# A change to a kernel

A Trainium2 kernel in raw Bass. Each change is traced through the code before it is run; then its result is given, and at the end why.

## The inputs

From the reference program:

~~~python
kernel_name = 'mk_seq_preln_d2_jaxref_r8_7814f9'
~~~

The reference program's inputs, by name, type and shape:

~~~text
L0_attn_x: float32 [8, 512, 128]
L0_attn_w: float32 [384, 128]
L0_attn_w_out: float32 [128, 128]
L0_ffn_router_w: float32 [8, 128]
L0_ffn_w1: float32 [8, 128, 512]
L0_ffn_b1: float32 [8, 512]
L0_ffn_w2: float32 [8, 512, 128]
L0_ffn_b2: float32 [8, 128]
L1_attn_w_attn: float32 [128, 144]
L1_attn_w_proj: float32 [128, 128]
L1_ffn_w_freq_real: float32 [128, 128]
L1_ffn_w_freq_imag: float32 [128, 128]
L1_ffn_bias: float32 [128]
~~~

## The kernel

This version passes the check below. Parts that the changes do not touch are left out, as marked.

~~~python
from collections import namedtuple
from contextlib import ExitStack
import concourse.bass as bass
from concourse import mybir
F32 = mybir.dt.float32
BF16 = mybir.dt.bfloat16
U32 = mybir.dt.uint32
I32 = mybir.dt.int32
ALU = mybir.AluOpType
ACT = mybir.ActivationFunctionType
AX = mybir.AxisListType
P = 128
HEADS = 16
# ... lines 14 to 16 left out
PARTS = 3
class Signal:
    START = 1
    def __init__(self, sem, per, step=1):
        self.sem, self.per, self.step = sem, per, step
    def at(self, turn, nth):
        return turn * (self.per * self.step) + (nth * self.step + self.START)
    def total(self, raised):
        return raised + self.START
def build(nc, x_in, w_qkv, w_out, router_w, w1, b1, w2, b2, w_attn, w_proj, wf_re, wf_im, f_bias,
          consts, out, layout):
    B, T, D = x_in.shape
    E, _, H = w1.shape
    NT = T // P
    L = D // HEADS
    CAP = max(1, int(T * 2.0 / E) + 1)
    HC = H // P
    SCALE = float(L) ** -0.5
# ... lines 35 to 41 stand in the diff
        def sb(name, shape, dt=F32):
            return ctx.enter_context(nc.sbuf_tensor(name, shape, dt))
        made = []
        def signal(name, per=1, step=1):
            made.append(Signal(ctx.enter_context(nc.semaphore(name)), per, step))
            return made[-1]
        def psum(name, banks):
            return ctx.enter_context(nc.psum_tensor(name, [P, 512 * banks], F32))
        bank = {i: psum(f"bank{i}", 1) for i in (0, 1, 2, 7)}
        wide, wide2 = psum("wide", 2), psum("wide2", 2)
        bank[5], bank[6] = wide2[:, 0:512], wide2[:, 512:1024]
        x_sb = sb("x_sb", [P, B, NT, D])
        cst = sb("cst", [P, layout["width"]])
        def const(name):
            a, n = layout[name]
            return cst[:, a:a + n]
# ... lines 58 to 71 left out
        r_raw = sb("r_raw", [E, D])
        w1_sb = sb("w1_sb", [P, E, H])
        w2_sb = sb("w2_sb", [P, E, HC, D])
        b1_raw = sb("b1_raw", [E * HC, P])
        b1T = sb("b1T", [P, E * HC])
        b2rep = sb("b2rep", [P, E, D])
        wa_sb = sb("wa_sb", [P, D + 2 * L])
        wp_sb = sb("wp_sb", [P, D])
        wf_sb = sb("wf_sb", [P, 2, D])
        fb_sb = sb("fb_sb", [P, D])
        a12 = sb("a12", [P, 2, D])
# ... lines 83 to 89 stand in the diff
        sd = sb("sd", [P, B, NT])
        rstd = sb("rstd", [P, B, NT])
        shift1 = sb("shift1", [P, B, NT])
        xln = sb("xln", [P, NT, D])
        xT = sb("xT", [P, T])
# ... lines 95 to 101 left out
        def scratch(name, shape, dt=F32):
            return stage[0].enter_context(nc.sbuf_tensor(name, shape, dt))
# ... lines 104 to 106 left out
        s_c = signal("consts_loaded", 1, 16)
# ... lines 108 to 112 left out
        s_zero = signal("unused_rows_zeroed")
# ... lines 114 to 123 left out
        def x_loads(sp, i):
            for b in range(i * B // 2, (i + 1) * B // 2):
                sp.dma_start(x_sb[:, b], x_in[b].rearrange("(k p) d -> p k d", p=P)).then_inc(s_x[i].sem, 16)
        def prep_sync(sp):
            x_loads(sp, 0)
            sp.dma_start(cst[:, :], consts).then_inc(s_c.sem, 16)
# ... lines 130 to 134 left out
            ):
                sp.dma_start(dst, src).then_inc(s_we.sem, 16)
            sp.dma_start(b2rep[:, :, :], b2.rearrange("(a e) d -> a e d", a=1).broadcast_to([P, E, D])).then_inc(s_we.sem, 16)
# ... lines 138 to 151 left out
        def prep_pe(pe):
            pe.wait_ge(s_started, LIN)
            pe.wait_ge(s_c.sem, s_c.total(16))
# ... lines 155 to 165 left out
            nc.tensor.matmul(bank[2][:, D:2 * D], re, dft_ns, start=False, stop=True).then_inc(s_prep_t.sem, 1)
            pe.wait_ge(s_prep_v.sem, s_prep_v.total(4))
            nc.tensor.matmul(bank[5][:, 0:D], a12[:, 0, :], dft_c, start=True, stop=False)
            nc.tensor.matmul(bank[5][:, 0:D], a12[:, 1, :], dft_ns, start=False, stop=True).then_inc(s_prep_t.sem, 1)
            pe.wait_ge(s_prep_v.sem, s_prep_v.total(6))
            nc.tensor.matmul(bank[7][:, 0:E], center, rT, start=True, stop=True).then_inc(s_prep_t.sem, 1)
        def prep_pe_logits(pe):
            pe.wait_ge(s_prep_v.sem, s_prep_v.total(8))
            nc.tensor.matmul(bank[7][:, E:2 * E], woT[:, :], rTc[:, :], start=True, stop=True).then_inc(s_prep_t.sem, 1)
        def prep_dve(dve):
            dve.wait_ge(s_c.sem, s_c.total(16))
            nc.vector.tensor_copy(ident_bf[:, :], ident).then_inc(s_idb.sem, 1)
            dve.wait_ge(s_prep_t.sem, s_prep_t.total(1))
            nc.vector.tensor_copy(wqT[:, 0:3 * D], bank[0][:, 0:3 * D]).then_inc(s_prep_v.sem, 1)
            nc.vector.tensor_copy(rT, bank[1][:, 0:E]).then_inc(s_prep_v.sem, 1)
            nc.vector.tensor_copy(b1T[:, :], bank[1][:, 64:64 + E * HC]).then_inc(s_prep_v.sem, 1)
            nc.vector.tensor_copy(a12[:, :, :].rearrange("p a d -> p (a d)"),
                                  bank[2][:, 0:2 * D]).then_inc(s_prep_v.sem, 1)
            nc.vector.tensor_copy(woT[:, :], bank[2][:, 2 * D:3 * D]).then_inc(s_prep_v.sem, 1)
            nc.vector.tensor_copy(b2T[:, :], bank[1][:, E:2 * E]).then_inc(s_prep_v.sem, 1)
            dve.wait_ge(s_prep_t.sem, s_prep_t.total(2))
            nc.vector.tensor_scalar(m_sb[:, :], bank[5][:, 0:D], 1.0 / D, None, ALU.mult).then_inc(s_prep_v.sem, 1)
            dve.wait_ge(s_prep_t.sem, s_prep_t.total(3))
            nc.vector.tensor_copy(rTc[:, :], bank[7][:, 0:E]).then_inc(s_prep_v.sem, 1)
        def prep_dve_logits(dve):
            dve.wait_ge(s_prep_t.sem, s_prep_t.total(4))
            nc.vector.tensor_copy(wor[:, :], bank[7][:, E:2 * E]).then_inc(s_prep_v.sem, 1)
# ... lines 193 to 232 left out
        A = lambda name, per=1: signal("lin_" + name, per)
# ... lines 234 to 264 left out
        def dve_lin_qmax(dve, b, par):
            dve.wait_ge(a_qv.sem, a_qv.at(b, NT))
            dve.wait_ge(a_qc.sem, a_qc.at(b, 0))
            nc.vector.tensor_reduce(qmax[:, :].rearrange("p (k h) -> p k h", h=HEADS), queries(par), AX.X, ALU.max).then_inc(a_qmax.sem, 1)
# ... lines 269 to 281 left out
        def dve_lin_prod(dve, b, k):
# ... lines 283 to 285 left out
            nc.vector.tensor_tensor(
                prod[:, k % 2, :].rearrange("p (h m l) -> p h m l", l=L, m=L),
                wide[:, :].rearrange("p (h m l) -> p h m l", l=L, m=L),
                qs[:, k, :].rearrange("p (h l) -> p h l", l=L).unsqueeze(2).broadcast_to([P, HEADS, L, L]), ALU.mult).then_inc(a_prod.sem, 1)
        def dve_lin_reduce(dve, b, k):
# ... lines 291 to 293 left out
            nc.vector.tensor_reduce(
                y_in[:, k, :], prod[:, k % 2, :].rearrange("p (hm l) -> p hm l", l=L), AX.X, ALU.add).then_inc(a_red.sem, 1)
        def dve_lin_state(dve, b):
            dve.wait_ge(a_stp.sem, a_stp.at(b, 1))
            dve.wait_ge(a_yTp.sem, a_yTp.at(b, 0))
            nc.vector.tensor_tensor(state[:, :, :], psS[:, 0:(NT - 1) * D].rearrange("p (k d) -> p k d", d=D),
                                    blockdiag.unsqueeze(1).broadcast_to([P, NT - 1, D]), ALU.mult).then_inc(a_st.sem, 1)
# ... lines 301 to 311 left out
        def dve_lin_turn(dve, b, par, tail=True, front=True):
# ... lines 313 to 352 left out
        def act_lin_xT(act, b):
            act.wait_ge(a_xTp.sem, a_xTp.at(b, 1))
            act.wait_ge(a_qkv.sem, a_qkv.at(b, 0))
            nc.scalar.activation(xT[:, :], psT[:, :], ACT.Copy).then_inc(a_xT.sem, 1)
        def act_lin_kx_qv(act, b, par, k, first=False):
# ... lines 358 to 365 left out
            nc.scalar.activation(qv[:, par, k, :], psq[:, D:3 * D + E], ACT.Copy).then_inc(a_qv.sem, 1)
# ... lines 367 to 370 left out
        def act_lin_qsT(act, b):
            act.wait_ge(a_qsTp.sem, a_qsTp.at(b, 1))
            act.wait_ge(a_yTp.sem, a_yTp.at(b, 0))
            nc.scalar.activation(tT[:, 0:(NT - 1) * P], psT[:, 0:(NT - 1) * P], ACT.Copy).then_inc(a_qsT.sem, 1)
        def act_lin_yT(act, b):
            act.wait_ge(a_yTp.sem, a_yTp.at(b, 1))
            act.wait_ge(a_lgp.sem, a_lgp.at(b, 0))
            nc.scalar.activation(yT[:, :], psY[:, :], ACT.Copy).then_inc(a_yT.sem, 1)
        def act_lin_turn(act, b, par, tail=True, front=True, ahead=True):
# ... lines 380 to 410 left out
        def pool_lin_shift(pool, b, par):
# ... lines 412 to 414 left out
            nc.gpsimd.tensor_tensor(q_sh[:, :, :].rearrange("p k (h l) -> p k h l", l=L), queries(par),
                                    qmax[:, :].rearrange("p (k h) -> p k h", h=HEADS).unsqueeze(3)
                                    .broadcast_to([P, NT, HEADS, L]), ALU.subtract).then_inc(a_qc.sem, 1)
        def pool_lin_logits(pool, b, par):
            pool.wait_ge(a_qv.sem, a_qv.at(b, NT))
            waits_end(pool)
            nc.gpsimd.tensor_tensor(lg[:, b], qv[:, par, :, 2 * D:2 * D + E],
                                    sd[:, b, :].unsqueeze(2).broadcast_to([P, NT, E]), ALU.mult).then_inc(a_lr.sem, 1)
# ... lines 423 to 427 left out
        def pool_lin_outer(pool, b, par, k, first=False):
# ... lines 429 to 440 left out
        def pool_lin_turn(pool, b, par, front=True):
# ... lines 442 to 477 left out
        def pe_lin_key_sums(pe, b, par, first=False):
# ... lines 479 to 534 left out
        def pe_lin_turn(pe, b, par, tail=True, front=True):
# ... lines 536 to 607 left out
        def route_dve(dve):
            nc.vector.scalar_tensor_tensor(out=shift1[:, :, :], in0=mv[:, :, :, 0], scalar=-1.0, in1=rstd[:, :, :],
                                           op0=ALU.mult, op1=ALU.mult).then_inc(s_shift.sem, 1)
            rows = lg[:, :, :, :].rearrange("p b k e -> p (b k) e")
# ... lines 612 to 616 left out
            nc.vector.tensor_reduce(rmax[:, :], rows, AX.X, ALU.max).then_inc(r_soft.sem, 1)
            dve.wait_ge(r_soft.sem, r_soft.total(MAX))
            nc.vector.tensor_tensor(rows, rows, spread(rmax[:, :]), ALU.subtract).then_inc(r_soft.sem, 1)
            dve.wait_ge(r_exp.sem, r_exp.total(1))
            nc.vector.tensor_reduce(rmax[:, :], rows, AX.X, ALU.add).then_inc(r_soft.sem, 1)
# ... lines 622 to 624 left out
            for j in range(NT // 2):
                nc.vector.tensor_tensor(sc[:, j].rearrange("p a b e -> p b a e"), lg[:, :, j::NT // 2, :],
                                        rmax[:, :].rearrange("p (b k) -> p b k", k=NT)[:, :, j::NT // 2].unsqueeze(3)
                                        .broadcast_to([P, B, 2, E]), ALU.mult).then_inc(r_soft.sem, 1)
# ... lines 629 to 685 left out
        def route_pool(pool):
            pool.wait_ge(a_x.sem, a_x.total(B))
            nc.gpsimd.iota(tokens[:, :], [[1, T]], base=0, channel_multiplier=0).then_inc(r_tok.sem, 1)
# ... lines 689 to 716 left out
        def route_sync(sp):
            for b in range(B):
                sp.wait_ge(r_xln.sem, r_xln.total((b + 1) * NT))
                sp.dma_start(of_sequence(xln_dram, b), rx[:, b]).then_inc(r_xd, 16)
        G = B // 2
        BY_PE = (5, 6, 7)
# ... lines 723 to 744 left out
        place = scratch("place", [P, len(BY_PE), T])
# ... lines 746 to 762 left out
        def moe_sync(sp):
            for b in BY_DMA:
                sp.wait_ge(a_x.sem, a_x.total(B))
                sp.dma_start(of_sequence(x_dram, b), x_sb[:, b]).then_inc(m_xw, 16)
            for b in BY_DMA:
                sp.wait_ge(m_sc[b], 16 * E)
                sp.dma_start(x_sb[:, b], of_sequence(x_dram, b)).then_inc(m_back[b], 16)
# ... lines 770 to 806 left out
        def dve_moe_gated(dve, e, half):
# ... lines 808 to 818 left out
            nc.vector.tensor_tensor(yg[:, e % 2, seqs, :], psYe[half][:, :].rearrange("p (b d) -> p b d", d=D),
                                    b2rep[:, e, :].unsqueeze(1).broadcast_to([P, G, D]), ALU.add).then_inc(m_yb, 1)
            dve.wait_ge(m_yb, 2 * e + half + 1)
            nc.vector.tensor_tensor(yg[:, e % 2, seqs, :], yg[:, e % 2, seqs, :],
                                    gate[:, seqs, e].unsqueeze(2).broadcast_to([P, G, D]), ALU.mult).then_inc(m_y, 1)
# ... lines 824 to 835 left out
        def dve_moe_last(dve, stage_no):
# ... lines 837 to 840 left out
            elif stage_no == LAST_HIDDEN:
                nc.vector.tensor_tensor(
                    hl_in[:, :, :, :].rearrange("p e c b -> p (e c) b"),
                    side[:, 0:E * HC * B].rearrange("p (n b) -> p n b", b=B),
                    b1T[:, :].unsqueeze(2).broadcast_to([P, E * HC, B]), ALU.add).then_inc(m_taken, 1)
            elif stage_no == LAST_OUTPUT:
                nc.vector.tensor_tensor(ylT[:, :, :].rearrange("p b e -> p e b"),
                                        side[:, 0:BE].rearrange("p (e b) -> p e b", b=B),
                                        b2T[:, :].unsqueeze(2).broadcast_to([P, E, B]), ALU.add).then_inc(m_taken, 1)
# ... lines 850 to 858 left out
        def dve_moe_stats(dve, n):
            if SEQ[n] in BY_PE:
                dve.wait_ge(m_taken, fill_no["scatter", E - 1, SEQ[n]])
            else:
                dve.wait_ge(m_done, BY_DMA.index(SEQ[n]) + 1)
# ... lines 864 to 919 left out
        def pe_moe_scatter(pe, e, b):
            pe.wait_ge(m_y, 2 * e + b // G + 1)
            pe.wait_ge(m_pl, len(BY_PE) * e + BY_PE.index(b) + 1)
# ... lines 923 to 992 left out
            for b in BY_PE:
                pe_moe_scatter(pe, E - 1, b)
        Q = lambda name, per=1, step=1: signal("mqa_" + name, per, step)
# ... lines 996 to 1012 stand in the diff
        q_mTp, q_mT, q_mrow = Q("max_T_psum"), Q("max_T"), Q("shift_rows", 1, 16)
        NX = NQ * NT * 2
        slots_of = [[(h, 1) for h in range(4)] if step % NT < 2 else [(0, 2), (2, 2)] for step in range(NQ * NT)]
        first_slot = [sum(map(len, slots_of[:step])) for step in range(NQ * NT + 1)]
        NS = first_slot[-1]
        assert NS % 3 == 0
        q_sp, q_p, q_pc = Q("scores_psum", NS), Q("exp", NS), Q("exp_causal", NX)
        q_av, q_o = Q("values_summed", NQ * NT), Q("o", NQ)
        q_oTp, q_rd, q_y = Q("o_back_psum", NT), Q("sum_inverse", NT), Q("y", NT)
        q_yTp, q_yT, q_prp, q_x = Q("yT_psum"), Q("yT"), Q("projected_psum"), Q("x_updated")
        new_stage()
        wq2 = scratch("wq2", [P, D])
        kv2 = scratch("kv2", [P, NT, 2 * L])
        kp = scratch("kp", [P, PARTS, NT, L], BF16)
        k_rest = scratch("k_rest", [P, NT, L])
# ... lines 1028 to 1035 stand in the diff
        pexp = scratch("pexp", [P, 4, 2, T])
        oT = scratch("oT", [P, 2, NQ, T])
        rd = scratch("rd", [P, 2, HEADS])
        y2 = scratch("y2", [P, NT, D])
        y2T = scratch("y2T", [P, T])
        mask_qk = scratch("mask_qk", [P, T])
# ... lines 1042 to 1048 stand in the diff
        STEPS = NQ * NT
# ... lines 1050 to 1056 stand in the diff
        LAST_TAIL = Tail({(0, "C"): 0, (1, "B"): 1, (2, "A"): 2, (2, "D"): 3}, {(0, "D"): 0, (1, "C"): 1, (2, "B"): 2, (3, "A"): 3},
# ... lines 1058 to 1065 stand in the diff
            spots = "CD" if s == SHIFT_STEP else "BDAC"
            usable = (2, 6)
            if RESIDUAL_STEP < s < STEPS - 1:
                usable += (1,)
# ... lines 1070 to 1076 stand in the diff
                    unit_bank.append(i)
                    unit_before.append(last_in.get(i, -1))
                    last_in[i] = u
                at_unit += n
        assert at_unit == NM and AHEAD == max_in[0, "A"].start
        LAST_IN_BANK = last_in
        LAST_AHEAD = max(u for u in range(AHEAD) if unit_bank[u] == 1)
        FIRST_LATE = max_in[KT_STEP + 1, "A"].start
        AFTER_TAIL = max_in[RESIDUAL_STEP + 1, "A"].start
        LAST_BEFORE_XT = max(u for u in range(FIRST_LATE) if unit_bank[u] == 0)
# ... lines 1087 to 1091 left out
        def dve_var_eps(dve, norm, lo, hi):
            dve.wait_ge(norm.mv.sem, norm.mv.total(hi))
            if norm is ln4:
                dve.wait_ge(q_xln.sem, q_xln.at(B, 0))
            nc.vector.tensor_scalar(sd[:, lo:hi, :], mv[:, lo:hi, :, 1], EPS, None, ALU.add).then_inc(ln_ve.sem, 1)
        def dve_inverse(dve, lo, hi, nth):
            dve.wait_ge(ln_sd.sem, ln_sd.total(nth))
            nc.vector.reciprocal(rstd[:, lo:hi, :], sd[:, lo:hi, :]).then_inc(ln_rstd.sem, 1)
            dve.wait_ge(ln_rstd.sem, ln_rstd.total(nth))
        def act_std(act, lo, hi, nth, preset=True):
# ... lines 1102 to 1104 left out
            nc.scalar.activation(sd[:, lo:hi, :], sd[:, lo:hi, :], ACT.Sqrt).then_inc(ln_sd.sem, 1)
# ... lines 1106 to 1119 left out
        def act_filter_xT(act, j):
# ... lines 1121 to 1123 left out
            nc.scalar.activation(fxT[:, j % 2, :], psFT[:, :], ACT.Copy).then_inc(f_xT.sem, 1)
# ... lines 1125 to 1131 left out
        def pe_filter_product(pe, j):
# ... lines 1133 to 1135 left out
            else:
                pe.wait_ge(q_mx.sem, q_mx.at(B, 0))
            for k in range(NT):
                ins = nc.tensor.matmul(psFY[j % 2][:, k * D:(k + 1) * D], fxT[:, j % 2, k * P:(k + 1) * P], m_sb[:, :],
# ... lines 1140 to 1146 stand in the diff
                if n:
                    dve.wait_ge(sig.sem, sig.at(b, n))
                if n % 2 == 0:
                    nc.vector.tensor_copy(part, whole if n == 0 else rest).then_inc(sig.sem, 1)
                else:
                    nc.vector.tensor_tensor(rest, whole if n == 1 else rest, part, ALU.subtract).then_inc(sig.sem, 1)
        def dve_k_parts(dve, b, ops=range(5)):
            dve.wait_ge(q_kv.sem, q_kv.at(b, 1))
            dve.wait_ge(q_kx.sem, q_kx.at(b, 0))
            split(dve, q_kpart, b, kv2[:, :, 0:L], k_rest[:, :, :], [kp[:, n] for n in range(PARTS)], ops)
# ... lines 1157 to 1163 stand in the diff
        def dve_v(dve, b, par):
            dve.wait_ge(q_kv.sem, q_kv.at(b, 1))
# ... lines 1166 to 1176 stand in the diff
                w = P * (k + 1)
                if n == 0:
                    dve.wait_ge(q_mpart.sem, q_mpart.at(b, 0))
                dve.wait_ge(q_smp.sem, q_smp.at(b, n + 1))
                if n >= 4:
                    dve.wait_ge(q_mx.sem, q_mx.at(b, n - 3))
                elif b:
                    dve.wait_ge(q_mx.sem, q_mx.at(b - 1, NM - 3 + n))
                for hh in range(nh):
                    at = slice(hh * w, hh * w + w)
# ... lines 1187 to 1189 left out
                ins.then_inc(q_mx.sem, 1)
        bank_in_turn = lambda n: bank[unit_bank[n]]
        bank_at_start = lambda n: psM4[n % len(psM4)]
        def dve_shift(dve, b):
            dve.wait_ge(q_mx.sem, q_mx.at(b, NM))
            dve.wait_ge(q_mTp.sem, q_mTp.at(b, 0))
            split(dve, q_mpart, b, mx[:, :, :], mx[:, :, :], [mp[:, :, n, :] for n in range(PARTS)])
        def dve_shift_T(dve, b):
            dve.wait_ge(q_mTp.sem, q_mTp.at(b, 1))
            dve.wait_ge(q_mrow.sem, q_mrow.at(b, 0))
            nc.vector.tensor_copy(mT[:, :], psA[:, :].bitcast(BF16)[0:PARTS * HEADS, 0:T]).then_inc(q_mT.sem, 1)
        def dve_divide(dve, b, k):
            dve.wait_ge(q_oTp.sem, q_oTp.at(b, k + 1))
            ps = psT[:, :].rearrange("p (h c) -> p h c", c=32)
            nc.vector.reciprocal(rd[:, k % 2, :], ps[:, :, L]).then_inc(q_rd.sem, 1)
# ... lines 1205 to 1216 left out
        def dve_turn(dve, b, tail=True, middle=True, front=True):
            for s in range(STEPS):
                for place in PLACES:
                    if tail and (s, place) == tail_of(b).residual:
                        dve_residual(dve, b - 1)
                    if middle and s == SHIFT_STEP and place == "A":
                        dve_shift(dve, b + 1)
                    if middle and s == SHIFT_STEP + 1 and place == "A":
                        dve_shift_T(dve, b + 1)
                    if middle and s < SHIFT_STEP:
                        dve_max(dve, b + 1, max_in[s, place], bank_in_turn)
                    elif front and s >= SHIFT_STEP:
# ... lines 1229 to 1236 stand in the diff
                    if front and s in Q_SPLIT_STEPS and place in "AC":
                        dve_q_parts(dve, b + 2, (2 * Q_SPLIT_STEPS.index(s) + "AC".index(place) + 1,))
                    if front and s == K_SPLIT_STEP:
                        dve_k_parts(dve, b + 2, {"A": (0,), "B": (1,), "C": (2, 3), "D": (4,)}[place])
                if front and s == SLOT_STEP:
                    dve_k_slots(dve, b + 2)
        def dve_ln3_shift(dve, lo, hi):
            nc.vector.scalar_tensor_tensor(out=shift1[:, lo:hi, :], in0=mv[:, lo:hi, :, 0], scalar=-1.0, in1=rstd[:, lo:hi, :],
                                           op0=ALU.mult, op1=ALU.mult).then_inc(s_shift.sem, 1)
        def mqa_dve(dve):
# ... lines 1247 to 1254 left out
            nc.vector.tensor_copy(wq2[:, :].rearrange("p (a l h) -> p a l h", a=2, l=L),
                                  wa_sb[:, 0:D].rearrange("p (a h l) -> p a l h", a=2, l=L)).then_inc(q_init.sem, 1)
            dve_moe_add(dve, last_scatter(SEQ[2]), SEQ[2])
            dve_moe_stats(dve, 2)
            dve_moe_stats(dve, 3)
            dve_moe_add_rest(dve, SEQ[4])
            dve_moe_stats(dve, 4)
# ... lines 1262 to 1269 stand in the diff
            nc.vector.memset(vx[:, :, :, L:L + 1], 1.0).then_inc(q_init.sem, 1)
            dve.wait_ge(q_init.sem, q_init.total(4))
            dve_v(dve, 0, 0)
            for n in range(5, B):
# ... lines 1274 to 1280 stand in the diff
            dve_max(dve, 0, range(PER_QUAD, 2 * PER_QUAD), bank_at_start)
            dve_q_parts(dve, 1)
            dve_k_parts(dve, 1)
            dve_k_slots(dve, 1)
            dve_max(dve, 0, range(2 * PER_QUAD, NM), bank_at_start)
            dve_shift(dve, 0)
            dve_shift_T(dve, 0)
            dve_max(dve, 1, range(AHEAD), bank_in_turn)
            for b in range(B):
                dve_turn(dve, b, tail=b > 0, middle=b + 1 < B, front=b + 2 < B)
# ... lines 1291 to 1323 left out
        def act_xT(act, b):
            act.wait_ge(q_xTp.sem, q_xTp.at(b, 1))
            act.wait_ge(q_kvp.sem, q_kvp.at(b, 0))
            nc.scalar.activation(xT[:, :], psA[:, :], ACT.Copy).then_inc(q_xT.sem, 1)
        def act_q_first_part(act, b):
            act.wait_ge(q_qp.sem, q_qp.at(b, 1))
            act.wait_ge(q_qpart.sem, q_qpart.at(b, 0))
            for half in range(2):
                act.wait_ge(q_row[half].sem, q_row[half].at(b, 0))
            nc.scalar.activation(qp[:, 0, :], psA[:, :], ACT.Copy).then_inc(q_qpart.sem, 1)
        def act_kv(act, b):
            act.wait_ge(q_kvp.sem, q_kvp.at(b, 1))
            act.wait_ge(q_kpart.sem, q_kpart.at(b, 0))
# ... lines 1337 to 1347 stand in the diff
                if parts is not None and i not in parts:
                    continue
                m = first_slot[step] + i
                act.wait_ge(q_sp.sem, q_sp.at(b, m + 1))
                act.wait_ge(q_av.sem, q_av.at(b, step - 1 if b or step else 0))
                nc.scalar.activation(pexp[:, (2 * step + h // 2) % 4, h % 2:h % 2 + nh, 0:w],
                                     psE[m % 3][:, 0:nh * w].rearrange("p (h t) -> p h t", h=nh),
                                     ACT.Exp, scale=SCALE).then_inc(q_p.sem, 1)
        def act_quad(act, b, qd):
            act.wait_ge(q_av.sem, q_av.at(b, (qd + 1) * NT))
            act.wait_ge(q_oTp.sem, q_oTp.at(b - 1 if b else 0, 0))
            nc.scalar.activation(oT[:, b % 2, qd, :], psO[:, :], ACT.Copy).then_inc(q_o.sem, 1)
        def act_yT(act, b):
            act.wait_ge(q_yTp.sem, q_yTp.at(b, 1))
            act.wait_ge(q_prp.sem, q_prp.at(b, 0))
            nc.scalar.activation(y2T[:, :], psT[:, :], ACT.Copy).then_inc(q_yT.sem, 1)
        def act_turn(act, b, tail=True, front=True):
            for s in range(STEPS):
# ... lines 1366 to 1378 left out
                if front and s in XLN_STEPS:
                    i = XLN_STEPS.index(s)
                    act_xln(act, b + 2, (2 * i, 2 * i + 1))
                if front and s == XT_STEP:
                    act_xT(act, b + 2)
                if front and s == Q_STEP:
                    act_q_first_part(act, b + 2)
# ... lines 1386 to 1392 stand in the diff
            act_xln(act, 0)
            act_xT(act, 0)
            for b in BY_DMA:
                act.wait_ge(m_back[b], 16)
# ... lines 1397 to 1403 stand in the diff
                act.wait_ge(q_kTp.sem, q_kTp.at(b, 1))
                nc.scalar.activation(kTm[0:QR, b, :], psA[:, :].bitcast(BF16)[0:QR, 0:T], ACT.Copy).then_inc(q_kTm.sem, 1)
                if b == 0:
# ... lines 1407 to 1418 left out
            act_filter_xT(act, B - 1)
        def q_rows(queue, b, half):
            if b >= QB:
# ... lines 1422 to 1436 stand in the diff
            sp_shift_rows(sp, 0)
            for b in range(B - 1):
                if b + 2 < B:
                    q_rows(sp, b + 2, 0)
                    q_rows(sp, b + 2, 1)
                sp_shift_rows(sp, b + 1)
        def pe_xT(pe, b, first=False):
            pe.wait_ge(q_xln.sem, q_xln.at(b, NT))
            if not first:
                pe.wait_ge(q_mx.sem, q_mx.at(b - 1, LAST_BEFORE_XT + 1))
            elif b:
                pe.wait_ge(q_kTm.sem, q_kTm.at(b, 0))
            for k in range(NT):
                ins = nc.tensor.transpose(psA[:, k * P:(k + 1) * P], xln[:, k, :], ident)
            ins.then_inc(q_xTp.sem, 1)
        def pe_q(pe, b):
            pe.wait_ge(q_xT.sem, q_xT.at(b, 1))
            pe.wait_ge(q_init.sem, q_init.total(1))
            nc.tensor.matmul(psA[:, :], wq2[:, :], xT[:, :], start=True, stop=True).then_inc(q_qp.sem, 1)
        def pe_kv(pe, b):
            pe.wait_ge(q_qpart.sem, q_qpart.at(b, 2))
            n = 2 * L
            for k in range(NT):
                ins = nc.tensor.matmul(psA[:, k * n:(k + 1) * n], xT[:, k * P:(k + 1) * P], wa_sb[:, D:D + n],
# ... lines 1461 to 1481 stand in the diff
                if before >= 0:
                    pe.wait_ge(q_mx.sem, q_mx.at(b, before + 1))
                elif i == 0:
                    pe.wait_ge(q_mT.sem, q_mT.at(b - 1, 1))
                else:
                    pe.wait_ge(q_mx.sem, q_mx.at(b - 1, NM if b == 1 else LAST_IN_BANK[i] + 1))
                if n >= AFTER_TAIL and i == 1:
# ... lines 1489 to 1500 stand in the diff
                pe.wait_ge(q_kTm.sem, q_kTm.at(b + 1, 1))
            for k in range(NT):
                ins = nc.tensor.transpose(psA[:, :].bitcast(BF16)[0:PARTS * HEADS, k * P:(k + 1) * P],
                                          mp[:, k].rearrange("p n h -> p (n h)"), ident_bf[:, :])
            ins.then_inc(q_mTp.sem, 1)
# ... lines 1506 to 1523 stand in the diff
            w = T - P * j
            pe.wait_ge(q_pc.sem, q_pc.at(b, 2 * step + 2))
            if j == 0:
                pe.wait_ge(q_v.sem, q_v.at(b, 1))
                pe.wait_ge(q_o.sem, q_o.at(b, qd))
            for g in range(4):
                ins = nc.tensor.matmul(psO[32 * g:32 * g + 32, j * P:T], vx[:, b % 2, j, :],
                                       pexp[:, (2 * step + g // 2) % 4, g % 2, 0:w], start=j == 0, stop=j == NT - 1)
            ins.then_inc(q_av.sem, 1)
        def pe_back(pe, b, k):
# ... lines 1534 to 1536 left out
            else:
                pe.wait_ge(q_mx.sem, q_mx.at(B, 0) if b + 2 >= B else q_mx.at(b + 2, LAST_AHEAD + 1))
# ... lines 1539 to 1553 left out
        def pe_turn(pe, b, tail=True, middle=True, front=True):
            for s in range(STEPS):
                for place in PLACES:
# ... lines 1557 to 1586 left out
                    if front and (s, place) == (KT_STEP, "B"):
                        pe_kT(pe, b + 2)
        def mqa_pe(pe):
# ... lines 1590 to 1594 left out
            pe.wait_ge(q_init.sem, q_init.total(4))
            pe_xT(pe, 1, first=True)
            pe_q(pe, 1)
# ... lines 1598 to 1606 stand in the diff
            for b in range(B):
                pe_turn(pe, b, tail=b > 0, middle=b + 1 < B, front=b + 2 < B)
            pe_filter_product(pe, IN_LAST_TURN - 1)
# ... lines 1610 to 1615 left out
        def filter_sync(sp):
            for j in range(B):
                sp.wait_ge(f_x.sem, f_x.at(j, 1))
                sp.dma_start(out[SEQ[j]].rearrange("(k p) d -> p k d", p=P), x_sb[:, SEQ[j]]).then_inc(f_out.sem, 16)
            sp.wait_ge(f_out.sem, f_out.total(16 * B))
        block = ctx.enter_context(nc.Block())
        @block.sync
        def _(sp):
            prep_sync(sp)
            sp.wait_ge(s_started, ALL)
# ... lines 1626 to 1630 left out
        def _(act):
            prep_act(act)
            act.wait_ge(s_started, LIN)
            act.wait_ge(s_c.sem, s_c.total(16))
# ... lines 1635 to 1642 left out
        @block.tensor
        def _(pe):
            prep_pe(pe)
            lin_pe(pe)
            pe.wait_ge(s_started, ALL)
            route_pe(pe)
            moe_pe(pe)
# ... lines 1650 to 1657 stand in the diff
                    dve.wait_ge(s_x[i // 2].sem, s_x[i // 2].total(16 * B // 2))
                ln1.dve_sequences(dve, i, 2)
            ln1.dve_var_eps(dve, B // 2)
# ... lines 1661 to 1667 left out
            route_dve(dve)
            moe_dve(dve)
            mqa_dve(dve)
# ... lines 1671 to 1676 stand in the diff
            mqa_pool(pool)
def constants():
    import numpy as np
    n = np.arange(P)
    angle = 2.0 * np.pi * ((n[:, None] * n[None, :]) % P) / P
    head = n // 8
    parts = {
        "ident": np.eye(P),
        "tri": n[:, None] <= n[None, :],
        "ones": np.ones((P, P)),
        "dft_c": np.cos(angle),
        "dft_s": np.sin(angle),
        "dft_ns": -np.sin(angle),
        "blockdiag": head[:, None] == head[None, :],
        "causal_qk": np.where(n[:, None] < n[None, :], NEG, 0.0),
        "half_base": 512.0 * ((n[:, None] % 64) // 8) + 256.0 * (n[:, None] // 64),
# ... lines 1693 to 1699 stand in the diff
        layout[name] = (at, a.shape[1])
        at += a.shape[1]
    layout["width"] = at
    return layout, np.concatenate([np.asarray(a, np.float32) for a in parts.values()], axis=1)
# ... lines 1704 to 1706 left out
def kernel(**inputs):
    import numpy as np
# ... lines 1709 to 1722 left out
~~~

## The check

Each version is built for the chip and then run in the instruction-level simulator with its race detector on. The run must end, and the outputs must be finite and agree with the reference within bounds. A version can fail by a data race, a semaphore race, a deadlock, NaN or inf, wrong values, a read of memory that it has not written, or a refusal by the build. The simulator fills memory that was never written with NaN and refuses most reads of bytes that still belong to an earlier tile.

## Change 1, to the kernel above

~~~diff
--- before.py
+++ after.py
@@ -35,7 +35,11 @@
     BE = B * E
     GC = 344
     assert CAP == P + 1 and D == P and E * CAP == 3 * GC and BE == 64
-    QR = PARTS * PARTS * L
+    BLOCKS = 2 * P // 16 - 1
+    QR = BLOCKS * L
+    LARGE = 6 * L
+    ROWS_OF_HALF = (((0, 3, 5), (1, 4, 6), (2, 7, 14)), ((8, 11, 13), (9, 12, 6), (10, 7, 14)))
+    KEYS_IN_BLOCKS = ((0, 0, 2, 0, 3), (1, 0, 2, 3, 5), (1, 0, 1, 7, 8), (2, 0, 2, 5, 7))
     NQ = HEADS // 4
     QB = 3
     with ExitStack() as ctx:
@@ -83,7 +87,7 @@
         m_sb = sb("m_sb", [P, D])
         ident_bf = sb("ident_bf", [P, P], BF16)
         rest_l = sb("rest_l", [BE, T])
-        kTm = sb("kTm", [P, 2, T], BF16)
+        kTm = sb("kTm", [P, QB, T], BF16)
         qT = sb("qT", [P, QB, HEADS, T], BF16)
         st6 = sb("st6", [P, 2, NT, 6])
         mv = sb("mv", [P, B, NT, 2])
@@ -996,17 +1000,18 @@
         q_init = Q("buffers_set")
         q_xln, q_xTp, q_xT, q_qp = Q("xln", NT), Q("xT_psum"), Q("xT"), Q("q_psum")
         q_kvp, q_kv, q_kpart, q_qpart = Q("kv_psum"), Q("kv"), Q("k_parts", 5), Q("q_parts", 5)
-        q_v, q_kx = Q("v"), Q("k_slots", PARTS)
-        q_kTp, q_kTm, q_kTe = Q("kT_psum"), Q("kT_for_max"), Q("kT_for_exp")
+        q_v, q_kx = Q("v"), Q("k_slots", len(KEYS_IN_BLOCKS))
+        q_kTp, q_kTm = Q("kT_psum"), Q("kT")
         q_row = [Q(f"q_rows_of_half_{half}", PARTS * PARTS, 16) for half in range(2)]
         F = lambda name, per=1, step=1: signal("filter_" + name, per, step)
         f_c, f_xln, f_xTp, f_xT, f_yp, f_b, f_x, f_out = (
             F("centered"), F("xln"), F("xT_psum"), F("xT"), F("y_psum"), F("biased"), F("x_updated"), F("stored", 1, 16))
         max_units = []
-        for h0 in range(0, HEADS, 4):
+        for h0 in range(0, HEADS // 2, 4):
             for k in range(NT):
                 nh = max(1, 4 // (k + 1) if k != 2 else 1)
-                max_units += [(k, h, nh) for h in range(h0, h0 + 4, nh)]
+                for h in range(h0, h0 + 4, nh):
+                    max_units += [(k, h, nh), (k, h + HEADS // 2, nh)]
         NM = len(max_units)
         PER_QUAD = NM // NQ
         q_smp, q_mx, q_mpart = Q("max_scores_psum", NM), Q("max", NM), Q("max_parts", 5)
@@ -1028,8 +1033,7 @@
         qp = scratch("qp", [P, PARTS, T], BF16)
         q_rest = scratch("q_rest", [P, T])
         vx = scratch("vx", [P, 2, NT, 32])
-        kx3 = scratch("kx3", [P, NT, PARTS, PARTS, L], BF16)
-        kTe = scratch("kTe", [P, 2, T], BF16)
+        kx3 = scratch("kx3", [P, NT, 2, 8, L], BF16)
         mx = scratch("mx", [P, NT, HEADS])
         mp = scratch("mp", [P, NT, PARTS, HEADS], BF16)
         mT = scratch("mT", [PARTS * HEADS, T], BF16)
@@ -1042,7 +1046,7 @@
         fx = scratch("fx", [P, 2, NT, D])
         fxT = scratch("fxT", [P, 2, T])
         masked = scratch("masked", [P, 4, T])
-        causal_qk, shift_rows = const("causal_qk"), const("shift_rows")
+        causal_qk = const("causal_qk")
         psM4 = (bank[1], bank[2], bank[6], bank[7])
         psA, psT, psO = bank[0], bank[1], bank[7]
         psE = (wide[:, 0:512], wide[:, 512:1024], wide2[:, 0:512])
@@ -1050,7 +1054,7 @@
         XLN_STEPS, XT_STEP, Q_STEP, KV_STEP, K_SPLIT_STEP, SLOT_STEP, KT_STEP = (0, 1), 2, 3, 5, 6, 7, 8
         Q_SPLIT_STEPS = (4, 5)
         RESIDUAL_STEP = 6
-        KTE_STEP, SHIFT_STEP = 2, 12
+        V_STEP, SHIFT_STEP = 2, 12
         Tail = namedtuple("Tail", "back divide yT yT_copy project residual stats")
         TAIL = Tail({(0, "D"): 0, (1, "D"): 1, (2, "D"): 2, (3, "D"): 3}, {(1, "B"): 0, (2, "B"): 1, (3, "B"): 2, (4, "B"): 3},
                     (4, "D"), 5, (6, "B"), (RESIDUAL_STEP, "D"), (7, "B"))
@@ -1058,8 +1062,8 @@
                          (3, "B"), 3, (4, "D"), (5, "B"), (6, "B"))
         tail_of = lambda b: LAST_TAIL if b == B - 1 else TAIL
         PLACES = "ABCD"
-        IN_STEP = (4, 3, 2, 2, 1, 2, 2, 2, 5, 4, 3, 3, 2, 4, 2, 3)
-        AHEAD = sum(IN_STEP[SHIFT_STEP:])
+        PAIRS_IN_STEP = (2, 2, 1, 1, 1, 1, 1, 0, 2, 2, 2, 1, 1, 1, 2, 2)
+        AHEAD = 2 * sum(PAIRS_IN_STEP[SHIFT_STEP:])
         max_in, unit_bank, unit_before, last_in = {}, [], [], {}
         at_unit = 0
         for s in (*range(SHIFT_STEP, STEPS), *range(SHIFT_STEP)):
@@ -1070,7 +1074,7 @@
             if s < XT_STEP or s > KT_STEP and s != SHIFT_STEP:
                 usable += (0,)
             for spot in PLACES:
-                n = 0 if spot not in spots else IN_STEP[s] // len(spots) + (spots.index(spot) < IN_STEP[s] % len(spots))
+                n = 2 * (spot in spots[:PAIRS_IN_STEP[s]])
                 max_in[s, spot] = range(at_unit, at_unit + n)
                 for u in max_in[s, spot]:
                     i = min(usable, key=lambda i: (last_in.get(i, -1), i == 0))
@@ -1140,7 +1144,9 @@
                                        start=True, stop=True)
             ins.then_inc(f_yp.sem, 1)
         def fill_k_slots(ops, n):
-            return ops(kx3[:, :, :, n, :], kp[:, n].unsqueeze(2).broadcast_to([P, NT, PARTS, L]))
+            part, g0, ng, lo, hi = KEYS_IN_BLOCKS[n]
+            return ops(kx3[:, :, g0:g0 + ng, lo % 8:lo % 8 + hi - lo, :],
+                       kp[:, part].unsqueeze(2).unsqueeze(2).broadcast_to([P, NT, ng, hi - lo, L]))
         def split(dve, sig, b, whole, rest, parts, ops=range(2 * PARTS - 1)):
             for n in ops:
                 part = parts[n // 2]
@@ -1157,7 +1163,7 @@
         def dve_k_slots(dve, b):
             dve.wait_ge(q_kpart.sem, q_kpart.at(b, 5))
             dve.wait_ge(q_kTp.sem, q_kTp.at(b, 0))
-            for n in range(PARTS):
+            for n in range(len(KEYS_IN_BLOCKS)):
                 fill_k_slots(nc.vector.tensor_copy, n).then_inc(q_kx.sem, 1)
         def dve_q_parts(dve, b, ops=range(1, 5)):
             split(dve, q_qpart, b, psA[:, :], q_rest[:, :], [qp[:, n] for n in range(PARTS)], ops)
@@ -1166,11 +1172,6 @@
             if b:
                 dve.wait_ge(q_av.sem, q_av.at(b - 1, 0))
             nc.vector.tensor_copy(vx[:, par, :, 0:L], kv2[:, :, L:2 * L]).then_inc(q_v.sem, 1)
-        def dve_kTe(dve, b, par):
-            dve.wait_ge(q_kTm.sem, q_kTm.at(b, 1))
-            if b:
-                dve.wait_ge(q_sp.sem, q_sp.at(b - 1, 0))
-            nc.vector.tensor_copy(kTe[0:QR, par, :], kTm[0:QR, par, :]).then_inc(q_kTe.sem, 1)
         def dve_max(dve, b, units, bank_of):
             for n in units:
                 k, h, nh = max_units[n]
@@ -1229,8 +1230,7 @@
                         dve_max(dve, b + 2, max_in[s, place], bank_in_turn)
                     if tail and (s, place) in tail_of(b).divide:
                         dve_divide(dve, b - 1, tail_of(b).divide[s, place])
-                    if middle and s == KTE_STEP and place == "A":
-                        dve_kTe(dve, b + 1, 1 - b % 2)
+                    if middle and s == V_STEP and place == "A":
                         dve_v(dve, b + 1, 1 - b % 2)
                     if tail and (s, place) == tail_of(b).stats:
                         dve_stats(dve, b - 1)
@@ -1262,8 +1262,7 @@
             dve_q_parts(dve, 0)
             nc.vector.memset(mask_qk[:, 0:T - P], 0.0)
             nc.vector.tensor_copy(mask_qk[:, T - P:T], causal_qk).then_inc(q_init.sem, 1)
-            nc.vector.memset(vx[:, :, :, :], 0.0)
-            nc.vector.tensor_copy(kTe[64:P, :, :], shift_rows[64:P, :].unsqueeze(2).broadcast_to([64, 2, T])).then_inc(q_init.sem, 1)
+            nc.vector.memset(vx[:, :, :, :], 0.0).then_inc(q_init.sem, 1)
             dve_k_parts(dve, 0)
             dve_k_slots(dve, 0)
             dve.wait_ge(q_init.sem, q_init.total(3))
@@ -1274,7 +1273,6 @@
                 dve_moe_add_rest(dve, SEQ[n])
                 dve_moe_stats(dve, n)
             dve_var_eps(dve, ln3, 2, B)
-            dve_kTe(dve, 0, 0)
             dve_max(dve, 0, range(PER_QUAD), bank_at_start)
             dve_inverse(dve, 2, B, 4)
             dve_ln3_shift(dve, 2, B)
@@ -1337,11 +1335,11 @@
             act.wait_ge(q_v.sem, q_v.at(b, 0))
             nc.scalar.activation(kv2[:, :, :], psA[:, 0:NT * 2 * L].rearrange("p (k n) -> p k n", k=NT),
                                  ACT.Copy).then_inc(q_kv.sem, 1)
-        def act_kT(act, b, par):
+        def act_kT(act, b):
             act.wait_ge(q_kTp.sem, q_kTp.at(b, 1))
-            act.wait_ge(q_smp.sem, q_smp.at(b - 1, 0))
-            act.wait_ge(q_kTe.sem, q_kTe.at(b - 1, 0))
-            nc.scalar.activation(kTm[0:QR, par, :], psA[:, :].bitcast(BF16)[0:QR, 0:T], ACT.Copy).then_inc(q_kTm.sem, 1)
+            if b >= QB:
+                act.wait_ge(q_sp.sem, q_sp.at(b - QB, NS))
+            nc.scalar.activation(kTm[0:QR, b % QB, :], psA[:, :].bitcast(BF16)[0:QR, 0:T], ACT.Copy).then_inc(q_kTm.sem, 1)
         def act_exp(act, b, step, parts=None):
             w = T - P * (step % NT)
             for i, (h, nh) in enumerate(slots_of[step]):
@@ -1386,7 +1384,7 @@
                 if front and s == KV_STEP:
                     act_kv(act, b + 2)
                 if front and s == KT_STEP:
-                    act_kT(act, b + 2, b % 2)
+                    act_kT(act, b + 2)
         def mqa_act(act):
             act_std(act, 0, 2, 3)
             act.wait_ge(s_shift.sem, s_shift.total(3))
@@ -1397,7 +1395,7 @@
             act_q_first_part(act, 0)
             act_xln(act, 1)
             act_kv(act, 0)
-            act.wait_ge(s_zero.sem, s_zero.total(2))
+            act.wait_ge(s_zero.sem, s_zero.total(3))
             for b in range(2):
                 if b:
                     act_kv(act, 1)
@@ -1422,15 +1420,15 @@
                 queue.wait_ge(q_sp.sem, q_sp.at(b - QB, NS))
             for n in range(PARTS):
                 queue.wait_ge(q_qpart.sem, q_qpart.at(b, 2 * n + 1))
-                for j in range(PARTS):
-                    row = (n * PARTS + j) * L
+                for block in ROWS_OF_HALF[half][n]:
+                    row = block * L
                     queue.dma_start(qT[row:row + L, b % QB, 8 * half:8 * half + 8, :],
                                     qp[64 * half:64 * half + 64, n, :]).then_inc(q_row[half].sem, 16)
         def sp_shift_rows(sp, b):
             sp.wait_ge(q_mT.sem, q_mT.at(b, 1))
             sp.dma_start(qT[QR:QR + PARTS, b % QB, :, :], mT[:, :]).then_inc(q_mrow.sem, 16)
         def mqa_sync(sp):
-            sp.wait_ge(s_zero.sem, s_zero.total(2))
+            sp.wait_ge(s_zero.sem, s_zero.total(3))
             q_rows(sp, 0, 0)
             q_rows(sp, 1, 0)
             q_rows(sp, 1, 1)
@@ -1461,21 +1459,26 @@
                                        start=True, stop=True)
             ins.then_inc(q_kvp.sem, 1)
         def pe_kT(pe, b):
-            pe.wait_ge(q_kx.sem, q_kx.at(b, PARTS))
+            pe.wait_ge(q_kx.sem, q_kx.at(b, len(KEYS_IN_BLOCKS)))
             pe.wait_ge(q_kv.sem, q_kv.at(b, 1))
             for k in range(NT):
                 ins = nc.tensor.transpose(psA[:, :].bitcast(BF16)[0:QR, k * P:(k + 1) * P],
-                                          kx3[:, k].rearrange("p n j l -> p (n j l)"), ident_bf[:, :])
+                                          kx3[:, k].rearrange("p g n l -> p (g n l)")[:, 0:QR], ident_bf[:, :])
             ins.then_inc(q_kTp.sem, 1)
-        def pe_max_unit(pe, b, n, place):
+        def pe_max_pair(pe, b, n, places):
             k, h, nh = max_units[n]
-            pe.wait_ge(q_row[h // 8].sem, q_row[h // 8].at(b, PARTS * PARTS))
+            for half in range(2):
+                pe.wait_ge(q_row[half].sem, q_row[half].at(b, PARTS * PARTS))
             pe.wait_ge(q_kTm.sem, q_kTm.at(b, 1))
             w = P * (k + 1)
             for hh in range(nh):
-                ins = nc.tensor.matmul(place[:, hh * w:(hh + 1) * w], qT[:, b % QB, h + hh, k * P:(k + 1) * P],
-                                       kTm[:, b % 2, 0:w], start=True, stop=True)
-            ins.then_inc(q_smp.sem, 1)
+                for half, place in enumerate(places):
+                    rows = slice(64 * half, 64 * half + LARGE)
+                    ins = nc.tensor.matmul(place[:, hh * w:(hh + 1) * w],
+                                           qT[rows, b % QB, 8 * half + h + hh, k * P:(k + 1) * P],
+                                           kTm[rows, b % QB, 0:w], start=True, stop=True)
+                    if hh == nh - 1:
+                        ins.then_inc(q_smp.sem, 1)
         def pe_max(pe, b, units, front):
             for n in units:
                 i, before = unit_bank[n], unit_before[n]
@@ -1489,12 +1492,13 @@
                     pe.wait_ge(q_x.sem, q_x.at(b - 1, 0))
                 if n >= FIRST_LATE and i == 0 and front:
                     pe.wait_ge(q_kTm.sem, q_kTm.at(b + 1, 1))
-                pe_max_unit(pe, b, n, bank[i])
+                if n % 2:
+                    pe_max_pair(pe, b, n - 1, (bank[unit_bank[n - 1]], bank[i]))
         def pe_max_at_start(pe, units):
-            for n in units:
+            for n in units[::2]:
                 if n >= len(psM4):
-                    pe.wait_ge(q_mx.sem, q_mx.at(0, n - len(psM4) + 1))
-                pe_max_unit(pe, 0, n, psM4[n % len(psM4)])
+                    pe.wait_ge(q_mx.sem, q_mx.at(0, n - len(psM4) + 2))
+                pe_max_pair(pe, 0, n, (psM4[n % len(psM4)], psM4[n % len(psM4) + 1]))
         def pe_shift(pe, b, front):
             pe.wait_ge(q_mpart.sem, q_mpart.at(b, 5))
             if front:
@@ -1506,18 +1510,16 @@
         def pe_scores(pe, b, step, parts=None):
             qd, j = divmod(step, NT)
             w = T - P * j
-            par = b % 2
             if step == 0:
                 pe.wait_ge(q_mrow.sem, q_mrow.at(b, 1))
-                pe.wait_ge(q_kTe.sem, q_kTe.at(b, 1))
             for i, (h, nh) in enumerate(slots_of[step]):
                 if parts is not None and i not in parts:
                     continue
                 m = first_slot[step] + i
                 pe.wait_ge(q_p.sem, q_p.at(b, m - 2 if b or m >= 2 else 0))
                 for hh in range(nh):
-                    ins = nc.tensor.matmul(psE[m % 3][:, hh * w:(hh + 1) * w], kTe[:, par, j * P:(j + 1) * P],
-                                           qT[:, b % QB, 4 * qd + h + hh, j * P:T], start=True, stop=True)
+                    ins = nc.tensor.matmul(psE[m % 3][:, hh * w:(hh + 1) * w], kTm[0:QR + PARTS, b % QB, j * P:(j + 1) * P],
+                                           qT[0:QR + PARTS, b % QB, 4 * qd + h + hh, j * P:T], start=True, stop=True)
                 ins.then_inc(q_sp.sem, 1)
         def pe_values(pe, b, step):
             qd, j = divmod(step, NT)
@@ -1598,9 +1600,9 @@
             pe.wait_ge(m_done, len(BY_DMA))
             pe_max_at_start(pe, range(2 * PER_QUAD))
             pe_kv(pe, 1)
-            pe_max_at_start(pe, range(2 * PER_QUAD, 3 * PER_QUAD))
+            pe_max_at_start(pe, range(2 * PER_QUAD, 3 * PER_QUAD + 1))
             pe_kT(pe, 1)
-            pe_max_at_start(pe, range(3 * PER_QUAD, NM))
+            pe_max_at_start(pe, range(3 * PER_QUAD + 1, NM))
             pe_shift(pe, 0, True)
             pe_max(pe, 1, range(AHEAD), True)
             pe_scores(pe, 0, 0)
@@ -1650,8 +1652,8 @@
             mqa_pe(pe)
         @block.vector
         def _(dve):
-            nc.vector.memset(kTm[64:P, :, :], 0.0).then_inc(s_zero.sem, 1)
-            nc.vector.memset(qT[64:P, :, :, :], 0.0).then_inc(s_zero.sem, 1)
+            nc.vector.memset(qT[64:P, :, 0:HEADS // 2, :], 0.0).then_inc(s_zero.sem, 1)
+            nc.vector.memset(qT[0:64, :, HEADS // 2:HEADS, :], 0.0).then_inc(s_zero.sem, 1)
             dve.wait_ge(s_started, LIN)
             for i in range(B // 2):
                 if i % 2 == 0:
@@ -1671,6 +1673,9 @@
         @block.gpsimd
         def _(pool):
             start_signals(pool)
+            pool.wait_ge(s_c.sem, s_c.total(16))
+            nc.gpsimd.tensor_copy(kTm[96:P, :, :], const("shift_rows")[96:P, :].unsqueeze(2).broadcast_to([P - 96, QB, T])).then_inc(s_zero.sem, 1)
+            pool.wait_ge(s_zero.sem, s_zero.total(3))
             lin_pool(pool)
             route_pool(pool)
             moe_pool(pool)
@@ -1693,7 +1698,7 @@
         "row_base": np.broadcast_to(512.0 * (np.arange(64) // 8)[None, :], (P, 64)),
         "center": np.eye(P) - 1.0 / P,
         "seqmask": ((n[:, None] % 64) // 8) == np.arange(8)[None, :],
-        "shift_rows": np.where((n >= 72) & (n < 75), -1.0, 0.0)[:, None],
+        "shift_rows": np.where((n >= 120) & (n < 123), -1.0, 0.0)[:, None],
     }
     layout, at = {}, 0
     for name, a in parts.items():
~~~

### Trace

1. The diff in order.
- Constants: `QR` goes from 72 to 15 blocks × 8 = 120; `LARGE` = 48; new tables place q parts and k parts in blocks.
- `kTm` gains a third slot (`QB`); signal `q_kTe` goes; `q_kx` counts 4.
- `max_units` now pairs head h with h+8.
- `kx3` becomes [P,4,2,8,8]; `kTe` is removed.
- `PAIRS_IN_STEP` replaces `IN_STEP`; each place holds 0 or 2 units.
- `fill_k_slots` is rewritten; `dve_kTe` is removed; the `q_init` third increment moves.
- `act_kT` writes slot `b % QB` and waits on `q_sp`; `s_zero` waits become `total(3)`.
- `q_rows` scatters by table; `pe_max_pair` uses rows 0:48 and 64:112; `pe_scores` uses rows 0:123.
- The zeroing memsets change; Pool writes `kTm[96:P]`; the constant `shift_rows` moves to rows 120..122.

2. Sizes. `CAP == P+1` and `E*CAP == 1032` give E=8, T=512, NT=4, L=8; `BE == 64` gives B=8. SBUF per partition: `kTm` +1024 bytes, `kx3` 576→1024, `kTe` −2048. The MQA stage shrinks by 576 bytes; the other stages grow by 1024. The total cannot be formed from the printed lines.

3. Does every block pair the right parts? Keys: entry (0,0,2,0,3) fills blocks 0-2 and 8-10 with part 0. (1,0,2,3,5) fills 3,4,11,12 with part 1. (1,0,1,7,8) fills 7 with part 1. (2,0,2,5,7) fills 5,6,13,14 with part 2. All of 0..14 are filled; block 15 is not, and `[:, 0:QR]` does not read it.
Half 0 queries: q0 at 0,3,5 meets k0,k1,k2; q1 at 1,4,6 meets k0,k1,k2; q2 at 2,7,14 meets k0,k1,k2. Half 1: q0 at 8,11,13; q1 at 9,12,6; q2 at 10,7,14; each again meets k0,k1,k2. Nine products per half, none repeated.

4. Are the unused q rows zero and the rest written? Heads 0-7 do not use blocks 8-13, rows 64..111; `qT[64:P, :, 0:HEADS // 2, :]` is zeroed. Heads 8-15 do not use blocks 0-5, rows 0..47; `qT[0:64, :, HEADS // 2:HEADS, :]` is zeroed. Rows 0..63 of heads 0-7 come from blocks 0-7, and rows 48..119 of heads 8-15 from blocks 6-14. Rows 120..122 for all heads come from `sp_shift_rows`. Rows 0:123 are all defined, with -1 in `kTm` rows 120..122.

5. Who orders the Pool copy against ACT? Pool writes rows 96..127 of all three slots, then increments `s_zero`; ACT's first copy writes rows 0..119 and waits `s_zero.total(3)`. Both DVE memsets and the Pool copy must be in. PE sees them through `q_kTm`. SP waits the same total before its `q_rows`. Pool's `s_c` wait depends only on the SP load, and its own `s_zero` wait on memsets that DVE issues without waiting, so no cycle appears. The copy covers 32 partitions, is SBUF to SBUF and touches no PSUM. The broadcast [32,1]→[32,1,1]→[32,3,512] is well formed.

6. Reuse of `kTm` slots. For b≥3 `act_kT` waits `q_sp.at(b - QB, NS)`, all score matmuls of b-3. At b+2=3 (turn 1) this means scores of 0, finished in turn 0. Max matmuls of b-3 precede those scores on PE. The wait closes both the hazard and any deadlock fear.

7. Unit counts. Per h0: (1+2+4+4)×2 = 22; two h0 give NM=44. `PAIRS_IN_STEP` sums to 22, so 44 units; `AHEAD` = 2×(1+1+2+2) = 12, and `max_in[0,"A"].start` is 12. Step 12 has one pair, in "C". Every place starts on an even unit, so `if n % 2` always completes a pair. `FIRST_LATE` is 34, `AFTER_TAIL` 30.

8. Can a pair share a PSUM bank? The Trainium skill on PSUM warns that two row tiles may not write one bank together. At start the banks are `psM4[n%4]` and the next, with n even: (1,2) or (6,7). In turns, the first pick sets `last_in[i] = u`, the largest value, so the second takes another bank from at least (2,6). The pair is always in two banks. Each half's increment rides its own last matmul; matmuls complete in program order by the TensorE page, so `q_smp` counts n+1 then n+2 match `q_smp.at(b, n + 1)`.

9. Head and order agreement: pair n even has h in 0..7; half 1 uses 8+h, which is `max_units[n+1]`. The max now uses six of nine products, so the shift is approximate, but it is the same shift for numerator and denominator; it stays close enough that exp is safe.

10. Start-up deadlock? PE unit 26 waits `q_mx` 24, so unit 23 of DVE, which follows `dve_k_slots(1)`; that needs `pe_kv(1)`, issued after unit 21. Pair 32 waits 30 and `pe_kT(1)` follows it. Bounds 22, 34, 44 are even. Pair 0 now needs both halves' rows of sequence 0. The issuer of half 1 is left out, but `act_q_first_part(1)` waits for those nine DMAs, and `pe_kv(1)` depends on that part. In the passing code `pe_kv(1)` preceded every unit of heads 8-15, so those DMAs could not have waited for it or for those units. Whether they could depend on an earlier unit is not printed.

11. In-turn deadlock? Rows of b+2 come from DVE steps 4,5 and its max starts at step 12; SP issues both halves before `sp_shift_rows(b+1)`. A pair waits for earlier units in its two banks, which DVE takes in an earlier place. Part of `pe_turn` is left out, but no printed line closes a cycle.

12. Removed waits. `q_kTe` guarded `kTe` only. PE already waited `q_kTm.at(b,1)` and both `q_row` totals in the max of b before `pe_scores(b)`. `q_init` still counts 4: wq2, mask, vx zero, vx ones; `total(3)` still orders the vx zeros before the ones.

13. Operand legality. K=48 at partitions 0 and 64 are allowed row starts, with both operands on the same base. The `fill_k_slots` copy has four free dims, [4, ng, w, 8]. The SBUF page speaks of a 4-D layout with partitions counted apart, and the destination's inner dims merge anyway. The transpose writes [0:120] in bf16, unit step. `q_kx.at(b, 4)` matches four increments.

14. Weighing. No printed line yields a fault. The riskiest new access is the concurrent row-tile pair writing PSUM, closed by `last_in[i] = u`, which keeps the two banks apart; next is the four-free-dim copy, then the unseen SBUF total. The forecast is a pass.

Verdict before the run: it passes the check (chance of passing: 77 in 100).

### Result

The version passed the check. It also gave the right result on a Trainium2 chip.

## Why change 1 passed

A near version failed with a data race:

~~~text
RaceCondition: Serialization hazard (Pool instruction with Q7 core 0 reading SBUF partitions 96-111 then Pool instruction with Q7 core 6 reading SBUF partitions 96-111): the earlier instruction is Pool instruction #5 and engine Pool is only synchronized with Pool instructions through #4 when the current instruction issues; two Q7 cores both reading, or both writing, the same 16 SBUF partitions at the same time can corrupt data and hang the Pool engine (seen on trn2 hardware). Make the Pool engine wait for the earlier instruction's completion before it issues the current one.
Earlier instruction:
[cut]
~~~

From that version to this one:

~~~diff
--- before.py
+++ after.py
@@ -1676,4 +1676,5 @@
             pool.wait_ge(s_c.sem, s_c.total(16))
             nc.gpsimd.tensor_copy(kTm[96:P, :, :], const("shift_rows")[96:P, :].unsqueeze(2).broadcast_to([P - 96, QB, T])).then_inc(s_zero.sem, 1)
+            pool.wait_ge(s_zero.sem, s_zero.total(3))
             lin_pool(pool)
             route_pool(pool)
~~~

The easiest place to break is the new Pool copy into `kTm[96:P, :, :]`. Its operands start at partition 96, and the Q7 cores are counted from the start partition, so core 0 serves partitions 96-111 and core 1 serves 112-127. A Pool instruction on all 128 partitions from 0 gives 96-111 to core 6. The GPSIMD page says that consecutive Pool instructions are no barrier between the cores, so both cores could read those partitions at once.

`pool.wait_ge(s_zero.sem, s_zero.total(3))`, placed before `lin_pool(pool)`, prevents this. The copy itself increments `s_zero`, and two DVE memsets give the other two of the three increments, so the wait can pass only after the copy has completed.

The near version lacks exactly this line. Its message names core 0 and then core 6, both reading partitions 96-111, with Pool synchronized only through #4. The earlier instruction, #5, is likely the copy reading `shift_rows`. The later one is likely an early instruction of `lin_pool`; its operands stand in lines left out. That two cores reading the same 16 partitions is a hazard comes from the message; the GPSIMD page warns only of stale reads.

The trace in hindsight. The forecast was right. One sentence of step 12 is false: `q_kTe` did not guard `kTe` only, since the old `act_kT` waited `q_kTe.at(b - 1, 0)` so that it did not overwrite the `kTm` slot that `dve_kTe` of b-2 still read. That did no harm, because `dve_kTe` is gone and the new `q_sp` wait of step 6 guards the slot. The other steps are not false. Step 5 came nearest to the deciding place: it read the Pool copy and Pool's own `s_zero` wait, but tested that wait only for "no cycle appears". It never asked what the wait orders on Pool itself, so the core 0 against core 6 hazard is not closed anywhere in the trace, and step 14 ranks the PSUM pair as riskiest instead. Recounts of 44 units, 22 pairs, `AHEAD` 12, `FIRST_LATE` 34 and the 576-byte shrinkage agree with the code. Steps 2, 10 and 11 left the space total, the issuer of half 1 and part of `pe_turn` open because lines are left out; the passing run settles those and the four-free-dim copy of step 13.

To carry over. When a change adds a Pool compute instruction whose operand starts at a partition other than 0, count the Q7 cores from that start and check that a Pool wait that proves its completion, or an explicit drain on Pool, stands before the next Pool instruction that gives those partitions to another core, even if both only read them.
